# A change to a kernel

A Trainium2 kernel in raw Bass. Each change is traced through the code before it is run; then its result is given, and at the end why.

## The inputs

From the reference program:

~~~python
kernel_name = 'mk_gnn_preln_d2_gnn_r8_45eb65'
~~~

The reference program's inputs, by name, type and shape:

~~~text
x: float32 [12500, 64]
src: int32 [200000]
dst: int32 [200000]
edge_attr_64: float32 [200000, 64]
L0_gnn_W1l: float32 [64, 64]
L0_gnn_W1r: float32 [64, 64]
L0_gnn_b1: float32 [64]
L0_gnn_W2l: float32 [64, 64]
L0_gnn_W2r: float32 [64, 64]
L0_gnn_b2: float32 [64]
L1_gnn_W1: float32 [192, 64]
L1_gnn_b1: float32 [64]
L1_gnn_W2: float32 [64, 64]
L1_gnn_b2: float32 [64]
~~~

## The kernel

This version passes the check below. Parts that the changes do not touch are left out, as marked.

~~~python
from contextlib import ExitStack
import concourse.bass as bass
from concourse import mybir
P = 128
N = 12500
E = 200000
D = 64
D1 = D + 1
BT = 30
BE = BT * P
NB = -(-E // BE)
FULL = E // BE
REST = E - FULL * BE
W = P
W_SHIFT = 7
WINDOWS = N // W + 1
ROWS = WINDOWS * W
LAST = N - (WINDOWS - 1) * W
GW = 7
GROUPS = WINDOWS // GW
SW = 2 * W
SW_SHIFT = 8
SRC_WINDOWS = -(-N // SW)
GU = 7
# ... lines 25 to 31 left out
ET = 6
ES = BT // ET
SUB = ET * P
REST_P = REST // ET
REST_T = REST - REST_P * ET
LAG = 2
CH = 8
ZC = 1264
PT = 10
PIECES = BT // PT
AT = 9
QUAD = 4
SRC_COLS = -(-SRC_WINDOWS // QUAD) * QUAD
PARTS = 3
# ... lines 46 to 50 left out
AX = mybir.AxisListType.X
# ... lines 52 to 58 left out
class Own:
    def __init__(self, nc, own, name):
        self.nc, self.own, self.name, self.all = nc, own, name, []
    def tmp(self, s, shape, dt=F32):
        return self.own.enter_context(self.nc.sbuf_tensor(f"{self.name}_{s}", shape, dt))
    def psum(self, s, shape, dt=F32):
        return self.own.enter_context(self.nc.psum_tensor(f"{self.name}_{s}", shape, dt))
# ... lines 66 to 71 left out
    def sems(self, *names):
        return [self.sem(s) for s in names]
# ... lines 74 to 82 left out
def link(eng, ins, sem, value):
    ins.then_inc(sem, 1)
    eng.wait_ge(sem, value)
MANY = 1 << 20
# ... lines 87 to 96 left out
def wide(v, n, shape):
    return v.unsqueeze(n).to_broadcast(shape)
def quads(v):
    return v.rearrange("p (n q) -> p n q", q=QUAD)
def same_number(dve, hot, nodes, number, g):
    shape = [P, GU, SW // QUAD, QUAD]
    return dve.tensor_tensor(hot[:].rearrange("p u (n q) -> p u n q", q=QUAD), wide(quads(nodes), 1, shape),
                             wide(number[:, GU * g:GU * (g + 1), :], 2, shape), ALU.is_equal)
def norm_vector(dve, k, s, part_ready, between=None):
    n = WINDOWS // s.parts
    for i in range(s.parts):
        part = slice(i * n, (i + 1) * n)
# ... lines 109 to 114 left out
    for i in range(s.parts):
        part = slice(i * n, (i + 1) * n)
        dve.wait_ge(s.squared, i + 1)
        last = dve.tensor_reduce(s.var[:, part], s.square[:, part, :], AX, ALU.add)
# ... lines 119 to 140 left out
        self.step, self.centred, self.squared, self.var_ready, self.root_ready = o.sems("step", "centred", "squared", "var_ready", "root_ready")
def constants(nc, ctx, k):
    def sb(name, shape, dt=F32):
        return ctx.enter_context(nc.sbuf_tensor(name, shape, dt))
    def dram(name, shape, dt=F32):
        return nc.dram_tensor(name, shape, dt).ap()
    def sem(name):
        return ctx.enter_context(nc.semaphore(name))
    k.got_landed = several(NG, sem, "got_landed")
    k.missed_landed = {name: [sem(f"{name}_{what}_landed") for what in ("got", "other", "attr")] for name in ("missed1", "missed2", "missed3")}
    k.ident = sb("ident", [P, P])
    k.ident_b = sb("ident_b", [P, P], BF16)
    k.before_b, k.ones_b = sb("before_b", [P, P], BF16), sb("ones_b", [P, P], BF16)
# ... lines 154 to 159 left out
    k.conv_w = dram("conv_w", [2, D, 2 * D])
    k.conv_b = [sb(f"conv{i}_b", [P, D]) for i in (1, 2)]
    k.edge_attr_w = sb("edge_attr_w", [P, 2, D])
    k.edge_b1 = sb("edge_b1", [P, D])
# ... lines 164 to 176 left out
    k.parts_table = dram("parts_table", [ROWS, PARTS * D], BF16)
    k.ids = dram("ids", [2, NB, BE], I32)
    k.b_table = dram("b_table", [ROWS + SW, PARTS * D], BF16)
# ... lines 180 to 183 left out
def setup(nc, k, io):
    with ExitStack() as own:
# ... lines 186 to 194 left out
        conv_w = o.tmp("conv_w", [D, 2, 2 * D])
# ... lines 196 to 208 left out
        cleared, ids_cleared, x_cleared, masks, w_landed, dst_float, src_float, relative, ids_turned, ids_kept = o.sems(
            "cleared", "ids_cleared", "x_cleared", "masks", "w_landed", "dst_float", "src_float", "relative", "ids_turned", "ids_kept")
        blocks_made, blocks_stored, offset_landed, row_landed, zeros_stored, w_turned, step, d_rows_made, d_rows_stored = o.sems(
            "blocks_made", "blocks_stored", "offset_landed", "row_landed", "zeros_stored", "w_turned", "step", "d_rows_made", "d_rows_stored")
        conv_w_kept, conv_w_stored = o.sems("conv_w_kept", "conv_w_stored")
# ... lines 214 to 217 left out
        def _(sp):
            most = NB // 16 * 16
            def load_ids(name, to, landed):
                for part in (slice(0, most), slice(most, FULL)):
                    sp.dma_start(to[part], io[name][part.start * BE:part.stop * BE].rearrange("(q e) -> q e", e=BE)).then_inc(landed, 16)
                sp.dma_start(to[FULL:NB, 0:REST], io[name][FULL * BE:E].rearrange("(q e) -> q e", q=1)).then_inc(landed, 16)
            def store(to, of, stored):
                for part in (slice(0, most), slice(most, FULL), slice(FULL, NB)):
                    sp.dma_start(to[part], of[part]).then_inc(stored, 16)
# ... lines 227 to 234 left out
            sp.dma_start(k.x[0:LAST, WINDOWS - 1, :], io["x"][(WINDOWS - 1) * W:N, :]).then_inc(x_landed[-1], 16)
# ... lines 236 to 240 left out
            for to, v in ((k.blocks[0], first), (k.blocks[1], offset), (k.pieces[0], lowest), (k.pieces[1], beyond)):
                sp.dma_start(to.rearrange("(q a) -> q a", q=NB), v[:]).then_inc(blocks_stored, 16)
# ... lines 243 to 248 left out
            sp.dma_start(k.conv_w.rearrange("i d c -> d i c"), conv_w[:]).then_inc(conv_w_stored, 16)
# ... lines 250 to 257 left out
        def _(act):
            for i, name in enumerate(("L0_gnn_W1l", "L0_gnn_W1r", "L0_gnn_W2l", "L0_gnn_W2r")):
                act.dma_start(w_rows[:, i, :], io[name]).then_inc(w_landed, 16)
            w1 = io["L1_gnn_W1"]
            for to, name in ((k.conv_b[0], "L0_gnn_b1"), (k.conv_b[1], "L0_gnn_b2"), (k.edge_b1, "L1_gnn_b1")):
                act.dma_start(to[:], io[name].rearrange("(a d) -> a d", a=1).to_broadcast([P, D])).then_inc(w_landed, 16)
            act.dma_start(k.edge_out[0:D, :], io["L1_gnn_W2"]).then_inc(w_landed, 16)
            act.dma_start(k.edge_out[D:D1, :], io["L1_gnn_b2"].rearrange("(a d) -> a d", a=1)).then_inc(w_landed, 16)
# ... lines 266 to 268 left out
            act.dma_start(windows_of_rows(k.b_table[ROWS:ROWS + SW, :]), zeros[:]).then_inc(zeros_stored, 16)
            def keep_ids(i):
                for g in range(i * half, (i + 1) * half):
                    t0, t1 = tile_groups[g % half]
                    to = (dst_f, src_i)[g // half]
# ... lines 274 to 281 left out
        def _(pool):
# ... lines 283 to 288 left out
            pool.affine_select(out=k.ident[:], in_=k.ident[:], pattern=[[-1, P]], compare_op=ALU.not_equal, fill=1.0,
# ... lines 290 to 297 left out
            for j in range(ES):
                last = pool.tensor_scalar(d_rows[:, j * ET:(j + 1) * ET, :], ids_f[1][:, j * SUB:(j + 1) * SUB].rearrange("q (p t) -> q t p", t=ET),
                                          beyond_f[:, j:j + 1], None, ALU.subtract)
            last.then_inc(d_rows_made, 1)
        @block.tensor
        def _(pe):
            pe.wait_ge(masks, 3)
            pe.wait_ge(w_landed, 16 * 11)
            for i in range(4):
                mm = pe.transpose(w_ps[:, i, :], w_rows[:, i, :], k.ident[0:D, 0:D])
            mm.then_inc(w_turned, 1)
            for g in range(2 * half):
# ... lines 310 to 316 left out
                for t in range(t0, t1):
                    mm = pe.transpose(ids_ps[g % 2][:, t - t0, :], ids_f[1 - g // half].rearrange("q (j p t) -> q j t p", j=ES, t=ET)[:, t // ET, t % ET, :],
                                      k.ident[0:NB, 0:NB])
                mm.then_inc(ids_turned, 1)
        @block.vector
        def _(dve):
            dve.memset(ids[1][32:NB, REST:], N).then_inc(ids_cleared, 1)
            dve.memset(ids[0][32:NB, REST:], NONE * SW).then_inc(ids_cleared, 1)
            dve.memset(k.x[:, WINDOWS - 1, :], 0.0).then_inc(x_cleared, 1)
            dve.memset(zeros[:], 0.0)
            dve.memset(k.ident[:], 0.0)
            dve.memset(ones[:], 1.0)
            dve.memset(k.ones_b[:], 1.0)
# ... lines 330 to 338 left out
            dve.tensor_scalar(beyond_f[:], lowest_f[:], least_f[:, 0:1], None, ALU.subtract)
            dve.tensor_scalar(dst, dst, least_f[:, 0:1], 1.0, ALU.subtract, ALU.add).then_inc(relative, 1)
            dve.tensor_copy(lowest[:], lowest_f[:])
            dve.tensor_scalar(beyond[:], lowest_f[:], least_f[:, 0:1], None, ALU.subtract)
            link(dve, dve.tensor_copy(least[:], least_f[:]), step, 4)
            dve.tensor_scalar(first[:], least[:], W_SHIFT, None, ALU.arith_shift_right)
            dve.tensor_scalar(offset[:], least[:], W - 1, None, ALU.bitwise_and).then_inc(blocks_made, 1)
            def part_ready(i, part):
                for j, piece in enumerate(pieces):
                    if i == piece[0]:
                        dve.wait_ge(x_landed[j], 32 if j == len(pieces) - 1 else 16)
            def keep_weights():
                dve.wait_ge(w_turned, 1)
                dve.tensor_copy(conv_w[:].rearrange("d i c -> d (i c)"), w_ps[:, 0:4, :].rearrange("i s o -> i (s o)")).then_inc(conv_w_kept, 1)
                for to, mask in ((k.ident_b, k.ident), (k.before_b, ones)):
                    dve.tensor_copy(to[:], mask[:])
                dve.tensor_copy(k.iota_b[:], k.iota[:, 0:P])
                dve.tensor_scalar(k.nodes_b[:], k.iota[:], 1.0, None, ALU.add)
            norm_vector(dve, k, norm, part_ready, keep_weights)
            dve.wait_ge(ids_kept, half)
            dve.tensor_copy(k.dst_no, dst_f)
            dve.wait_ge(offset_landed, 32)
            link(dve, dve.tensor_scalar(reach[:], reach_i[:], float(W), float(SW), ALU.add, ALU.min), step, 5)
            to = dst_f.rearrange("p b (j t) -> p (b j) t", j=ES)
            link(dve, dve.tensor_tensor(to, to, wide(reach[:].rearrange("p b j -> p (b j)"), 2, [P, NB * ES, ET]), ALU.is_gt), step, 6)
            dve.wait_ge(ids_kept, 2 * half)
            link(dve, dve.tensor_scalar(window_i[:], src_i[:], SW_SHIFT, None, ALU.arith_shift_right), step, 7)
            dve.scalar_tensor_tensor(k.src_window, dst_f, float(NONE), window_i[:], ALU.mult, ALU.add)
# ... lines 367 to 373 stand in the diff
        cols = 2 * D if paired else weights.shape[-1]
# ... lines 375 to 387 stand in the diff
            own.callback(o.clear)
        block = own.enter_context(nc.Block())
        last = GROUPS - 1
        def rows_of(g, h):
            return k.parts[:, group(g)] if resident else rows[h][:]
        def staggered(eng, *stages):
            def body(g, h, used, n):
                for stage, lag in stages:
                    if n >= lag:
                        stage(g - lag, (h - lag) % 2, used + (h - lag) // 2, n if n == MANY else n - lag)
            in_rings(eng, GROUPS, 2, body, rounds=2)
            for late in range(1, 1 + max(lag for _, lag in stages)):
                for stage, lag in stages:
                    if lag >= late:
                        g = last + late - lag
                        stage(g, g % 2, g // 2, MANY)
        @block.vector
        def _(dve):
            def put(g, h, used, n):
                if n >= 2:
                    dve.wait_ge(turned, g - 1)
                feed(dve, stage[h][:, 0:GW, :], g, step).then_inc(staged, 1)
            def take(g, h, used, n):
                if not split:
                    dve.wait_ge(product, g + 1)
                    if n >= 2:
                        dve.wait_ge(stored[h], 16 * used)
# ... lines 415 to 430 stand in the diff
                staggered(dve, (put, 0), (third_part, 3), (take, 2))
        @block.tensor
        def _(pe):
            def turn(g, h, used, n):
                wait_alone(pe, staged, g + 1)
                if n >= 2:
                    wait_alone(pe, h_t_ready, g - 1)
                for i in range(turns):
                    of = stage[h][:, 2 * i:2 * i + 2, :].rearrange("p w d -> p (w d)") if paired else stage[h][:, i, :]
                    mm = pe.transpose(turn_ps[h][0:across, i, :], of, k.ident[:])
                mm.then_inc(turned, 1)
            def products(g, h, used, n):
# ... lines 443 to 454 stand in the diff
            staggered(pe, (turn, 1), (products, 2))
        @block.scalar
        def _(act):
            def turn_back(g, h, used, n):
                act.wait_ge(turned, g + 1)
                if n >= 2:
                    act.wait_ge(product, g - 1)
                act.activation(h_t[h][:], turn_ps[h][0:across, 0:turns, :], ACT.Relu if relu else ACT.Copy).then_inc(h_t_ready, 1)
            def first_part(g, h, used, n):
# ... lines 464 to 472 stand in the diff
            else:
                staggered(act, (turn_back, 1), (second_part, 3), (first_part, 2))
        if stored is None:
            return
        @block.sync
        def _(sp):
            to = windows_of_rows(out[0:(WINDOWS - 1) * W, :] if out is not None else table[0:ROWS, :])
            if paired:
                for part, w in weights:
                    for i in range(2):
                        sp.dma_start(both_w[i * D:(i + 1) * D, i, part], w).then_inc(w_landed, 16)
            def body(g, h, used, n):
                sp.wait_ge(rows_ready if split else kept, g + 1)
                if out is not None and isinstance(g, int) and g == last:
                    sp.dma_start(to[:, g * GW:WINDOWS - 1, :], rows[h][:, 0:GW - 1, :]).then_inc(stored[h], 16)
                    sp.dma_start(out[(WINDOWS - 1) * W:N, :], rows[h][0:LAST, GW - 1, :]).then_inc(stored[h], 16)
                else:
                    sp.dma_start(to[:, bass.ds(g * GW, GW), :], rows_of(g, h).rearrange("p w i d -> p w (i d)") if split else rows[h][:]).then_inc(stored[h], 16)
            for g in range(2):
                body(g, g, 0, g)
            with sp.Fori(1, GROUPS // 2 - 1) as i:
                for h in range(2):
                    body(2 * i + h, h, i, MANY)
            for g in (last - 1, last):
                body(g, g % 2, g // 2, MANY)
            for h in range(2):
                sp.wait_ge(stored[h], 16 * (GROUPS // 2) + (16 if out is not None and h == last % 2 else 0))
class Sorting:
    def __init__(self, k, o):
# ... lines 502 to 504 left out
        self.earlier, self.tile_rows = o.tmp("earlier", [BT, SRC_WINDOWS], BF16), o.tmp("tile_rows", [BT, BT, P], BF16)
# ... lines 506 to 513 left out
        self.numbered, self.member_made, self.planes_made, self.counted, self.earlier_kept, self.ranked, self.ranks_kept, self.chosen_made = o.sems(
            "numbered", "member_made", "planes_made", "counted", "earlier_kept", "ranked", "ranks_kept", "chosen_made")
        self.rank_taken, self.rank_kept, self.rank_spread, self.hot_made, self.scattered, self.slots_taken, self.row_turned, self.row_made = o.sems(
            "rank_taken", "rank_kept", "rank_spread", "slot_hot_made", "scattered", "slots_taken", "row_turned", "row_made")
        self.tables_made, self.row_stored, self.missed_summed, self.step = o.sems("tables_made", "row_stored", "missed_summed", "sort_step")
    def spread_numbers(self, act, c, h, n):
        if n >= 2:
            wait_alone(act, self.planes_made, c - 1)
        act.copy(self.number[h][:].rearrange("p i t q -> p (i t) q"),
                 wide(self.k.numbers[:, bass.ds(c, 1)].rearrange("p c i t -> p (c i t)"), 2, [P, 3 * BT, QUAD])).then_inc(self.numbered, 1)
    def members(self, dve, c, h, n):
        shape = [P, BT, SRC_COLS // QUAD, QUAD]
        dve.wait_ge(self.numbered, c + 1)
        dve.tensor_tensor(self.member[:].rearrange("p t (n q) -> p t n q", q=QUAD), wide(quads(self.k.iota_b[:, 0:SRC_COLS]), 1, shape),
                          wide(self.number[h][:, 0], 2, shape), ALU.is_equal).then_inc(self.member_made, 1)
    def plane(self, dve, c, h, n, i):
        shape = [P, BT, SRC_COLS // QUAD, QUAD]
# ... lines 531 to 534 left out
        made = dve.tensor_tensor(self.planes[:, :, i, :].rearrange("p t (n q) -> p t n q", q=QUAD), self.member[:].rearrange("p t (n q) -> p t n q", q=QUAD),
                                 wide(self.number[h][:, 1 + i], 2, shape), ALU.mult)
        if i:
            made.then_inc(self.planes_made, 1)
    def count(self, pe, c, n):
# ... lines 540 to 542 left out
        for t in range(BT):
            mm = pe.matmul(self.count_ps[0:BT, 0:SRC_WINDOWS], self.k.later_tile[:, BT - 1 - t:2 * BT - 1 - t], self.member[:, t, 0:SRC_WINDOWS],
                           start=(t == 0), stop=(t == BT - 1))
        mm.then_inc(self.counted, 1)
    def keep_earlier(self, act, c, n):
# ... lines 548 to 550 left out
        act.copy(self.earlier[:], self.count_ps[0:BT, 0:SRC_WINDOWS]).then_inc(self.earlier_kept, 1)
    def prefix(self, pe, c, n, j):
# ... lines 553 to 559 left out
        to = self.rank_ps[:, 0:PT * SRC_WINDOWS].rearrange("p (t w) -> p t w", w=SRC_WINDOWS)
        pe.matmul(to, self.k.before_b[:], self.member[:, j * PT:(j + 1) * PT, 0:SRC_WINDOWS], start=True, stop=False, skip_group_check=True)
        for t in tiles:
            mm = pe.matmul(to[:, t - j * PT, :], self.tile_rows[:, t, :], self.earlier[:], start=False, stop=(t == tiles[-1]), skip_group_check=True)
        mm.then_inc(self.ranked, 1)
    def keep_ranks(self, act, c, n, j):
# ... lines 566 to 568 left out
        act.copy(self.ranks[:, j * PT:(j + 1) * PT, :].rearrange("p t w -> p (t w)"), self.rank_ps[:, 0:PT * SRC_WINDOWS]).then_inc(self.ranks_kept, 1)
    def choose(self, dve, c, n):
        dve.wait_ge(self.ranks_kept, PIECES * c + PIECES)
        dve.tensor_tensor(self.ranks[:], self.ranks[:], self.member[:, :, 0:SRC_WINDOWS], ALU.mult).then_inc(self.chosen_made, 1)
    def sum_chosen(self, dve, c, n):
# ... lines 574 to 576 left out
        dve.tensor_reduce(self.rank[:], self.ranks[:], AX, ALU.add).then_inc(self.rank_taken, 1)
    def keep_rank(self, act, c):
        wait_alone(act, self.rank_taken, c + 1)
        act.copy(self.rank_of[:, bass.ds(c, 1), :].rearrange("p c t -> p (c t)"), self.rank[:]).then_inc(self.rank_kept, 1)
    def spread_rank(self, dve, c):
        dve.wait_ge(self.rank_taken, c + 1)
        dve.tensor_copy(self.rank_quads[:], wide(self.rank[:], 2, [P, BT, QUAD])).then_inc(self.rank_spread, 1)
    def slots(self, dve, c, n, j):
# ... lines 585 to 588 left out
        shape = [P, PT, P // QUAD, QUAD]
        dve.tensor_tensor(self.hot[:, j * PT:(j + 1) * PT, :].rearrange("p t (n q) -> p t n q", q=QUAD), wide(quads(self.k.iota_b[:]), 1, shape),
                          wide(self.rank_quads[:, j * PT:(j + 1) * PT, :], 2, shape), ALU.is_equal).then_inc(self.hot_made, 1)
    def scatter(self, pe, c, n, j):
# ... lines 593 to 597 left out
        to = self.slot_ps[:, 0:2 * SRC_WINDOWS].rearrange("p (i w) -> p i w", i=2)
        for t in range(j * PT, (j + 1) * PT):
            mm = pe.matmul(to, self.hot[:, t, :], self.planes[:, t, :, 0:SRC_WINDOWS], start=(t == 0), stop=(t == BT - 1))
        if j == PIECES - 1:
            mm.then_inc(self.scattered, 1)
# ... lines 603 to 607 left out
    def take_slots(self, act, c, n):
# ... lines 609 to 614 left out
        act.copy(k.slot_dst[:, bass.ds(c, 1), :].rearrange("p c w -> p (c w)"), self.slot_ps[:, SRC_WINDOWS:2 * SRC_WINDOWS]).then_inc(self.slots_taken, 1)
    def take_row(self, act, c, n):
# ... lines 617 to 619 left out
        act.copy(self.row[:], self.row_ps[0:SRC_WINDOWS, 0:P]).then_inc(self.row_made, 1)
# ... lines 621 to 629 left out
        for i, part in enumerate((slice(0, n), slice(n, NB))):
# ... lines 631 to 646 left out
def conv(nc, k, name, sorting):
    with ExitStack() as own:
        o = Own(nc, own, name)
        cols = D1 if sorting else D
        fetched = [1 + g % 2 for g in range(NG)]
        steps = [[(u, min(u + 2, GU - n)) for u in range(0, GU - n, 2)] for n in fetched]
# ... lines 653 to 661 left out
        rows = several(bufs, o.tmp, "rows", [P, 2, PARTS * D + 2], BF16)
# ... lines 663 to 665 left out
        zero_made, zeros_stored = (None, None) if sorting else o.sems("zero_made", "zeros_stored")
        wide_cols = PARTS * D + (1 if sorting else 0)
        rows_ps, sums = several(banks, o.psum, "rows_ps", [P, 512]), pair(o.psum, "sums", [P, 512])
        got, index = [o.tmp(f"got{g}", [P, n, PARTS * D + 2], BF16) for g, n in enumerate(fetched)], pair(o.tmp, "index", [P, NG, FETCHED], U32)
        got_landed, done = k.got_landed, 0 if sorting else NB
        index_made, rows_numbered = o.sems("index_made", "rows_numbered")
# ... lines 672 to 677 left out
        moved_ps = s.slot_ps[:, 256:512] if sorting else o.psum("moved_ps", [P, 512])[:, 256:512]
        landed = several(NG, o.sem, "landed")
        begun, hot_t_made, hot_d_made, expanded, copied, reduced, summed, dst_ready, moved, added = o.sems(
            "begun", "hot_t_made", "hot_d_made", "expanded", "copied", "reduced", "summed", "dst_ready", "moved", "added")
        own.callback(o.clear)
        block = own.enter_context(nc.Block())
        ahead = 2 if sorting else 0
# ... lines 685 to 702 left out
        def sorts(b, lag):
            return sorting and (not isinstance(b, int) or 0 <= b + lag < NB)
        @block.sync
        def _(sp):
            def load(b, n):
                if sorting:
# ... lines 709 to 716 left out
            if not sorting:
                sp.wait_ge(zero_made, 1)
                to = k.sorted.rearrange("(p r) d -> p (r d)", p=P)
                for i in range(RB * RING_ROWS * D // P // ZC):
                    sp.dma_start(to[:, i * ZC:(i + 1) * ZC], zero[:]).then_inc(zeros_stored, 16)
            with sp.Fori(1, NB) as b:
                load(b, MANY)
            if not sorting:
                sp.wait_ge(zeros_stored, 16 * (RB * RING_ROWS * D // P // ZC))
        @block.gpsimd
        def _(pool):
            pool.memset(k.acc[:], 0.0).then_inc(begun, 1)
            if sorting:
                pool.tensor_copy(s.tile_rows[:], wide(k.ident_b[0:BT, 0:BT], 2, [BT, BT, P])).then_inc(s.tables_made, 1)
            else:
                pool.memset(zero[:], 0.0).then_inc(zero_made, 1)
            def number_rows(b, h, n):
                if n >= 2:
                    wait_alone(pool, reduced, NG * (b - 1))
                wait_alone(pool, s.slots_taken, b + 1)
                units = k.slot_src[:, bass.ds(b, 1), :].rearrange("p b (g u) -> p (b g) u", u=GU)[:, :, GU - FETCHED:GU]
                pool.tensor_tensor(row_no[:], units, k.first_row[:], ALU.add).then_inc(rows_numbered, 1)
                wait_alone(pool, rows_numbered, b + 1)
                pool.tensor_copy(index[h][:], row_no[:]).then_inc(index_made, 1)
            def fetch(b, h, n):
                if sorting:
                    number_rows(b, h, n)
                wait_alone(pool, index_made, b + 1)
                for g in range(NG):
                    if n >= 1:
                        wait_alone(pool, reduced, NG * (b - 1) + g + 1)
                    for f in range(fetched[g]):
                        at = FETCHED - fetched[g] + f
                        pool.indirect_dma_start(got[g][:, f, 0:PARTS * D], None, k.parts_table, bass.IndirectOffsetOnAxis(ap=index[h][:, g, at:at + 1], axis=0)).then_inc(got_landed[g], 16)
            if sorting:
                pool.wait_ge(begun, 2)
            for b in range(2):
                fetch(b, b, b)
            with pool.Fori(1, NB // 2) as i:
# ... lines 756 to 763 stand in the diff
                g, (u0, u1) = i // ns, steps[i // ns][i % ns]
                if i % ns == 0:
                    pe.wait_ge(hot_t_made, NG * b + g + 1)
                if n >= 1 or i >= 2:
                    pe.wait_ge(copied, bs * b + i - 1)
                for u in range(u0, u1):
                    at = (u - u0) * PARTS * D
                    for v in range(2):
                        mm = pe.matmul(rows_ps[(bs * h + i) % banks][:, at:at + PARTS * D], hot_t[home[g]][:, v, u * P:(u + 1) * P],
                                       k.parts[:, 2 * (GU * g + u) + v].rearrange("p i d -> p (i d)"), start=(v == 0), stop=(v == 1))
                mm.then_inc(expanded, 1)
            def reduce(b, h, n, i):
                g, (u0, u1) = i // ns, steps[i // ns][i % ns]
                if i % ns == 0:
                    pe.wait_ge(hot_d_made, NG * b + g + 1)
                if i == 0 and n >= 2:
                    pe.wait_ge(summed, b - 1)
                here = [(u, rows[i % bufs][:, u - u0, 0:wide_cols]) for u in range(u0, u1)]
                if i % ns == ns - 1 and fetched[g]:
                    pe.wait_ge(got_landed[g], 16 * fetched[g] * (done + b + 1))
                    here += [(GU - fetched[g] + f, got[g][:, f, 0:wide_cols]) for f in range(fetched[g])]
                for u, row in here:
                    for v in range(2):
                        mm = pe.matmul(sums[h][:, v * wide_cols:(v + 1) * wide_cols], hot_d[home[g]][:, u, v * P:(v + 1) * P], row,
                                       start=(i == 0 and u == 0 and v == 0), stop=(i == bs - 1 and u == GU - 1), skip_group_check=True)
                if i % ns == ns - 1:
                    mm.then_inc(reduced, 1)
            def move(b, n):
# ... lines 792 to 794 left out
                to = [moved_ps[:, v * cols:(v + 2) * cols] for v in range(2)]
                of = block_sum[:, :, 0:cols]
                pe.matmul(to[0].rearrange("p (v d) -> p v d", v=2), moved_to[:, 0:P], of, start=True, stop=False, skip_group_check=True)
                pe.matmul(to[1].rearrange("p (v d) -> p v d", v=2), moved_to[:, P:SW], of, start=False, stop=True, skip_group_check=True).then_inc(moved, 1)
# ... lines 799 to 839 left out
            if sorting:
                s.sum_missed(pe)
        @block.scalar
        def _(act):
            act.wait_ge(begun, 2)
            def copy_rows(b, h, i):
                n = steps[i // ns][i % ns][1] - steps[i // ns][i % ns][0]
                act.wait_ge(expanded, bs * b + i + 1)
                act.copy(rows[i % bufs][:, 0:n, 0:PARTS * D], rows_ps[(bs * h + i) % banks][:, 0:n * PARTS * D].rearrange("p (u d) -> p u d", u=n)).then_inc(copied, 1)
            def take_dst(b, h, n):
# ... lines 850 to 853 left out
                act.copy(dst_of[h][:], wide(k.slot_dst[:, bass.ds(b, 1), :].rearrange("p b w -> p (b w)"), 2, [P, SRC_WINDOWS, QUAD])).then_inc(dst_ready, 1)
                if not sorting:
# ... lines 856 to 859 left out
                    act.copy(index[h][:], row_of[:, bass.ds(b, 1)].rearrange("p b g f -> p (b g) f")).then_inc(index_made, 1)
# ... lines 861 to 891 left out
        def _(dve):
            for r in rows + got:
                last = dve.memset(r[:], 1.0)
            last.then_inc(begun, 1)
            def make_hot(b, h, n, g):
# ... lines 897 to 901 left out
                for v in range(2):
                    last = dve.tensor_scalar(hot_t[hot][:, v, 0:n_cols], slot_row[lane[g]][:, 0:n_cols], k.node_of[:, v:v + 1], None, ALU.is_equal)
                last.then_inc(hot_t_made, 1)
# ... lines 905 to 908 left out
                same_number(dve, hot_d[hot], k.nodes_b[:] if sorting else nodes_ps[:, 0:SW // 2].bitcast(BF16), dst_of[h], g).then_inc(hot_d_made, 1)
            def take(b, h, n):
# ... lines 911 to 915 left out
                dve.tensor_reduce(block_sum[:, :, 0:D], both[:, :, 0:PARTS * D].rearrange("p v (i d) -> p v d i", i=PARTS), AX, ALU.add).then_inc(summed, 1)
            def add(b, n):
# ... lines 918 to 922 left out
                dve.tensor_tensor(part, part, moved_ps[:, 0:3 * cols].rearrange("p (v d) -> p v d", v=3), ALU.add).then_inc(added, 1)
# ... lines 924 to 967 left out
def sum_edges(nc, k, edge_attr):
    with ExitStack() as own:
        o = Own(nc, own, "edge")
        acc, sub = k.acc, ET * D
        attr, dst_row, rows = (several(ES, o.tmp, s, shape, dt) for s, shape, dt in (("attr", [P, sub], F32), ("dst_row", [P, ET * P], BF16), ("rows", [P, ET, D], F32)))
# ... lines 973 to 979 left out
        left = pair(o.tmp, "left", [P, GW, D])
        parts = several(max(home) + 1, o.tmp, "parts", [P, GU, PARTS, D1], BF16)
        src_of = pair(o.tmp, "src_of", [P, SRC_WINDOWS, QUAD], BF16)
        attr_ps, rows_ps, nodes_ps = o.psum("attr_ps", [P, 4, P]), o.psum("rows_ps", [P, CH, D]), o.psum("nodes_ps", [P, 512])
# ... lines 984 to 986 left out
        turned, attr_ready, hot_b_made, product, rows_ready, index_made = o.sems("turned", "attr_ready", "hot_b_made", "product", "rows_ready", "index_made")
        split, a_first, a_second, src_ready, rest_landed, nodes_kept = o.sems("split", "a_first", "a_second", "src_ready", "rest_landed", "nodes_kept")
        hot_t_made, expanded, totaled, first_made, left_made, second_made, third_made, summed, added = o.sems(
# ... lines 990 to 992 left out
        def in_turn(eng, slot, step=None, blocks=2):
# ... lines 994 to 1021 left out
        def one_on(b, n, j):
            if j >= ES:
                to = (b + 1, n if n == MANY else n + 1, 0)
            else:
                to = (b, n, j + 1)
            return to if j != ES - 1 and j <= ES and placed(to[0], to[2]) else None
        @block.sync
        def _(sp):
            last = edge_attr[FULL * BE:FULL * BE + REST_P * ET, :].rearrange("(p t) d -> p (t d)", t=ET)
            rest = edge_attr[FULL * BE + REST_P * ET:E, :].rearrange("(p t) d -> p (t d)", p=1)
# ... lines 1032 to 1065 left out
        def _(pool):
            def slot(b, h, n, j):
# ... lines 1068 to 1075 left out
                used = REST_P + 1 if isinstance(b, int) and b == NB - 1 else P
# ... lines 1077 to 1083 left out
        def _(pe):
            pe.sem_inc(expanded, NG)
            pe.sem_inc(summed, 2 * NG)
            def turn(b, n, j):
# ... lines 1088 to 1091 left out
                for i in range(ET // 2):
                    mm = pe.transpose(attr_ps[:, i, :], attr[j][:, i * P:(i + 1) * P], k.ident[:])
                mm.then_inc(turned, 1)
            def products(b, n, j):
                q = ES * b + j
                to = home_of_part[j]
# ... lines 1098 to 1104 left out
                for t in range(ET):
                    for i in range(PARTS):
                        mm = pe.matmul(rows_ps[:, t, :], hot_b[to][:, t * P:(t + 1) * P], b_win[j][:, i * D:(i + 1) * D],
                                       start=False, stop=(t == ET - 1 and i == PARTS - 1), skip_group_check=True)
                mm.then_inc(product, 1)
            def expand(b, j):
# ... lines 1111 to 1113 left out
                for u in range(GU):
                    for v in range(2):
                        for i in range(PARTS):
                            mm = pe.matmul(a_ps[at][:, u, :], hot_t[at][:, v, u * P:(u + 1) * P], k.parts[:, 2 * (GU * j + u) + v, i, :],
                                           start=(v == 0 and i == 0), stop=(v == 1 and i == PARTS - 1))
                mm.then_inc(expanded, 1)
            def sum_up(b, g):
                number, at = NG * b + g, home[g]
                pe.wait_ge(third_made, number + 1 + NG + 1)
                for w in range(2 * GU):
# ... lines 1124 to 1126 left out
                    to = sums[half][:, (w % GU) * D1:(w % GU + 1) * D1]
                    for i in range(PARTS):
                        n = D1 if i == 0 else D
                        mm = pe.matmul(to[:, 0:n], hot[at][:, u, v * P:(v + 1) * P], parts[at][:, u, i, 0:n], start=(i == 0), stop=(i == PARTS - 1), skip_group_check=True)
# ... lines 1131 to 1148 left out
        def _(act):
# ... lines 1150 to 1155 left out
            def rest(b, n, j):
# ... lines 1157 to 1161 left out
            def first_part(b, g):
# ... lines 1163 to 1166 left out
            def second_part(b, g):
# ... lines 1168 to 1203 left out
        def _(dve):
# ... lines 1205 to 1228 left out
            def make_hot_t(b, g):
# ... lines 1230 to 1232 left out
                for v in range(2):
                    last = dve.tensor_scalar(hot_t[at][:, v, :], slot_row[g][:], k.node_of[:, v:v + 1], None, ALU.is_equal)
# ... lines 1235 to 1264 left out
            def slot(b, h, n, j):
# ... lines 1266 to 1286 left out
                if n == 1 and j == NG - 1:
                    dve.wait_ge(split, 2 * GROUPS)
# ... lines 1289 to 1296 left out
def add_missed(nc, k, name, io, table, cols, edges):
    with ExitStack() as own:
# ... lines 1299 to 1305 left out
        attr_t, rest, row = o.tmp("attr_t", [D, P]), o.tmp("rest", [P, D]), o.tmp("row", [P, D1])
# ... lines 1307 to 1309 left out
        table_stored, tables_made, ids_landed, ids_taken, index_made = o.sems("table_stored", "tables_made", "ids_landed", "ids_taken", "index_made")
        got_landed, other_landed, attr_landed = k.missed_landed[name]
        rows_taken = o.sem("rows_taken")
        turned, attr_ready, attr_product, spread_made, product, cleared, added, counted, step = o.sems(
# ... lines 1314 to 1320 left out
        def _(sp):
            with missing(sp):
                sp.dma_start(windows_of_rows(table), k.parts[:].rearrange("p w i d -> p w (i d)")).then_inc(table_stored, 16)
                sp.wait_ge(table_stored, 16)
                with sp.Fori(0, 2) as part:
                    with sp.Fori(0, NB) as b:
                        sp.wait_ge(ids_taken, part * NB + b + 1)
                        for i, to in enumerate((src_i, dst_i)):
                            sp.dma_start(to[:].rearrange("p (j t) -> p j t", j=ES), k.ids[i, bass.ds(b, 1), :].rearrange("a (j p t) -> (a p) j t", j=ES, t=ET)).then_inc(ids_landed, 16)
        @block.gpsimd
        def _(pool):
            with missing(pool):
# ... lines 1333 to 1335 left out
                with pool.Fori(0, 2) as part:
                    with pool.Fori(0, NB) as b:
                        number = part * NB + b
                        wait_alone(pool, index_made, number + 1)
                        for t in range(BT):
                            wait_alone(pool, rows_taken, number * BT + t + 1)
                            pool.indirect_dma_start(got[:].rearrange("p i d -> p (i d)"), None, table, bass.IndirectOffsetOnAxis(ap=row_no[:, t:t + 1], axis=0)).then_inc(got_landed, 16)
                            if edges:
                                pool.indirect_dma_start(other[:].rearrange("p i d -> p (i d)"), None, k.b_table, bass.IndirectOffsetOnAxis(ap=other_no[:, t:t + 1], axis=0)).then_inc(other_landed, 16)
                                pool.indirect_dma_start(attr[:, 0:D], None, io["edge_attr_64"], bass.IndirectOffsetOnAxis(ap=attr_no[:, t:t + 1], axis=0)).then_inc(attr_landed, 16)
        @block.tensor
        def _(pe):
            with missing(pe):
                with pe.Fori(0, 2) as part:
                    wait_alone(pe, cleared, part + 1)
                    with pe.Fori(0, NB) as b:
                        for t in range(BT):
                            tile = (part * NB + b) * BT + t
                            if edges:
                                pe.wait_ge(attr_landed, tile * 16 + 16)
                                pe.transpose(attr_ps[:, 0:P], attr[:], k.ident[:]).then_inc(turned, 1)
# ... lines 1357 to 1359 left out
                            for i, bank in enumerate(banks):
                                mm = pe.matmul(bank[:, 0:per_bank * cols], hot_node[:], spread[:, i * per_bank:(i + 1) * per_bank, :].rearrange("p w d -> p (w d)"),
                                               start=False, stop=False, skip_group_check=True)
                            mm.then_inc(product, 1)
        @block.vector
        def _(dve):
            with missing(dve):
# ... lines 1367 to 1371 left out
                with dve.Fori(0, 2) as part:
                    for bank in banks:
                        last = dve.memset(bank[:], 0.0)
                    last.then_inc(cleared, 1)
                    with dve.Fori(0, NB) as b:
# ... lines 1377 to 1381 left out
                        dve.tensor_scalar(attr_no[:], edge_no[:], block_start[:, bass.ds(b, 1)], float(E - 1), ALU.add, ALU.min).then_inc(index_made, 1)
                        link(dve, dve.tensor_scalar(real[:], src_i[:], N, None, ALU.is_lt), step, done + 1)
                        link(dve, dve.scalar_tensor_tensor(missed[:], k.place[:, bass.ds(b, 1), :].rearrange("p b t -> p (b t)"), float(SLOTS), real[:], ALU.is_ge, ALU.mult), step, done + 2)
# ... lines 1385 to 1390 left out
                        for t in range(BT):
                            tile, at = number * BT + t, done + 6 + per_tile * t
                            dve.wait_ge(got_landed, tile * 16 + 16)
                            link(dve, dve.tensor_tensor(rest[:], got[:, 1, :], got[:, 2, :], ALU.add), step, at + 1)
                            link(dve, dve.tensor_tensor(row[:, 0:D], rest[:], got[:, 0, :], ALU.add), step, at + 2)
                            if edges:
                                dve.wait_ge(other_landed, tile * 16 + 16)
                                link(dve, dve.tensor_tensor(rest[:], other[:, 1, :], other[:, 2, :], ALU.add), step, at + 3)
                                link(dve, dve.tensor_tensor(rest[:], rest[:], other[:, 0, :], ALU.add), step, at + 4)
                                link(dve, dve.tensor_tensor(row[:, 0:D], row[:, 0:D], rest[:], ALU.add), step, at + 5)
# ... lines 1401 to 1404 left out
                                link(dve, dve.tensor_tensor(row[:, 0:D], row[:, 0:D], attr_ps[:, P:P + D], ALU.add), step, at + 7)
# ... lines 1406 to 1409 left out
                            dve.tensor_scalar(hot_node[:], k.iota[:, 0:P], key_node[:, t:t + 1], missed[:, t:t + 1], ALU.is_equal, ALU.mult)
                            link(dve, dve.tensor_scalar(hot_window[:], k.iota[:, bass.ds(part * half, half)], key_window[:, t:t + 1], None, ALU.is_equal), step, at + 9)
                            dve.tensor_tensor(spread[:], wide(row[:, 0:cols], 1, [P, half, cols]), wide(hot_window[:], 2, [P, half, cols]), ALU.mult).then_inc(spread_made, 1)
                            dve.wait_ge(product, tile + 1)
                            dve.sem_inc(step, 1)
                    for i, bank in enumerate(banks):
                        to = k.acc[:, bass.ds(part * half + i * per_bank, per_bank), 0:cols]
                        last = dve.tensor_tensor(to, to, bank[:, 0:per_bank * cols].rearrange("p (w d) -> p w d", d=cols), ALU.add)
                    link(dve, last, added, part + 1)
            if cols == D1:
                link(dve, dve.tensor_scalar(k.inv_count[:], k.acc[:, 0:WINDOWS, D], 1.0, None, ALU.max), counted, 1)
                dve.reciprocal(k.inv_count[:], k.inv_count[:])
def second_norm(nc, k, acc):
    with ExitStack() as own:
        o = Own(nc, own, "norm1")
        norm, mean_ready, x_ready = Norm(k, o), o.sem("mean_ready"), o.sem("x_ready")
        block = own.enter_context(nc.Block())
        @block.vector
        def _(dve):
            def part_ready(i, part):
                dve.wait_ge(mean_ready, i + 1)
                link(dve, dve.tensor_tensor(k.x[:, part, :], k.x[:, part, :], norm.square[:, part, :], ALU.add), x_ready, i + 1)
            norm_vector(dve, k, norm, part_ready)
        @block.gpsimd
        def _(pool):
            n = WINDOWS // norm.parts
            for i in range(norm.parts):
                part = slice(i * n, (i + 1) * n)
                pool.tensor_tensor(norm.square[:, part, :], acc[:, part, 0:D], wide(k.inv_count[:, part], 2, [P, n, D]), ALU.mult).then_inc(mean_ready, 1)
        @block.scalar
        def _(act):
            norm_scalar(act, k, norm)
def group(g):
    return bass.ds(g * GW, GW)
def program(nc, io, out):
    k = Core()
    shape = [P, GW, D]
    with ExitStack() as ctx:
        constants(nc, ctx, k)
# ... lines 1449 to 1458 stand in the diff
        def keep_x(dve, part, g, rows, step):
            return dve.tensor_tensor(k.x[:, group(g), :], k.x[:, group(g), :], part, ALU.add)
        def feed_sums(dve, stage, g, step):
            return dve.tensor_copy(stage[:], acc[:, group(g), :])
        def keep_out(dve, part, g, rows, step):
            link(dve, dve.tensor_tensor(rows[:], part, wide(k.inv_count[:, group(g)], 2, shape), ALU.mult), step, g + 1)
            return dve.tensor_tensor(rows[:], rows[:], k.x[:, group(g), :], ALU.add)
        with ExitStack() as own:
            k.own = own.enter_context(nc.sbuf_tensor("own_part", [P, WINDOWS, D], F32))
            k.numbers = own.enter_context(nc.sbuf_tensor("numbers", [P, NB, 3, BT], BF16))
# ... lines 1469 to 1484 stand in the diff
INS = ["x", "src", "dst", "edge_attr_64", "L0_gnn_W1l", "L0_gnn_W1r", "L0_gnn_b1", "L0_gnn_W2l", "L0_gnn_W2r", "L0_gnn_b2",
       "L1_gnn_W1", "L1_gnn_b1", "L1_gnn_W2", "L1_gnn_b2"]
def kernel(**inputs):
    import numpy as np
    import concourse.bacc as bacc
    from concourse import mybir as mb
    from concourse.bass_utils import run_bass_kernel_spmd
    nc = bacc.Bacc("TRN2", target_bir_lowering=False, num_devices=1)
    arrays, io = {}, {}
    for name in INS:
        a = np.ascontiguousarray(inputs[name])
        arrays[f"in_{name}"] = a
        io[name] = nc.dram_tensor(f"in_{name}", a.shape, mb.dt.from_np(a.dtype), kind="ExternalInput").ap()
    out = nc.dram_tensor("out_0", (N, D), mb.dt.float32, kind="ExternalOutput").ap()
    program(nc, io, out)
    r = run_bass_kernel_spmd(nc, [arrays], core_ids=[0])
    return r.results[0]["out_0"]
~~~

## The check

Each version is built for the chip and then run in the instruction-level simulator with its race detector on. The run must end, and the outputs must be finite and agree with the reference within bounds. A version can fail by a data race, a semaphore race, a deadlock, NaN or inf, wrong values, a read of memory that it has not written, or a refusal by the build. The simulator fills memory that was never written with NaN and refuses most reads of bytes that still belong to an earlier tile. The race detector takes semaphore waits and drains, with what follows from them, as order. Queue order serves between TensorE's matmuls and transposes, except in the row-tile case below; on another engine it does not order a compute instruction's write after an earlier compute instruction's read, whatever the distance. It also counts as data races, when nothing orders them, two engines on one PSUM bank and 32-partition quadrant, reads included; two matmuls from different row tiles of one tiling mode into one bank and quadrant; and two Pool instructions in which different Q7 cores both read or both write the same 16 partitions, the cores being counted from each operand's start partition. A wait on an engine's compute instruction covers its earlier compute instructions. Most reads of SBUF or PSUM bytes last written under another tensor's name are refused, padding included.

## Change 1, to the kernel above

~~~diff
--- before.py
+++ after.py
@@ -367,7 +367,7 @@
             link(dve, dve.tensor_scalar(src_i[:], src_i[:], SW - 1, None, ALU.bitwise_and), step, 8)
             dve.tensor_scalar(k.src_no, src_i[:], 1, None, ALU.add)
             dve.tensor_scalar(k.shift_to[:], offset_i[:], k.part_no[:, 0:1], None, ALU.add)
-def project(nc, k, name, depth, weights, feed, relu, table, keep, steps=False, out=None, resident=False):
+def project(nc, k, name, depth, weights, feed, relu, table, keep, steps=False, out=None, resident=False, bias=None, own_part=None):
     with ExitStack() as own:
         o = Own(nc, own, name)
         paired = depth == D
@@ -375,13 +375,16 @@
         turns, across = (GW // 2 + 1, P) if paired else (GW, depth)
         stage, h_t = pair(o.tmp, "stage", [P, 2 * turns if paired else GW, depth]), pair(o.tmp, "h_t", [across, turns, P])
         both_w, w_landed = (o.tmp("both_w", [P, 2, cols]), o.sem("w_landed")) if paired else (None, None)
+        if paired:
+            bias_left, bias_parts, bias_rows = o.tmp("bias_left", [PARTS, D]), o.tmp("bias_parts", [PARTS, PARTS, D], BF16), o.tmp("bias_rows", [PARTS, 2, 2, D], BF16)
+            bias_step, bias_made = o.sems("bias_step", "bias_made")
         split = resident or table is not None
         if not resident:
             rows = pair(o.tmp, "rows", [P, GW, PARTS, D], BF16) if split else pair(o.tmp, "rows", [P, GW, D])
         left = pair(o.tmp, "left", [P, GW, D]) if split else (None, None)
         turn_ps, rows_ps = pair(o.psum, "turn_ps", [P, turns if paired else GW + 1, P]), pair(o.psum, "rows_ps", [P, GW + 1, P])
         staged, turned, h_t_ready, product, kept = o.sems("staged", "turned", "h_t_ready", "product", "kept")
-        first_ready, second_ready, rows_ready = o.sems("first_ready", "second_ready", "rows_ready") if split else (None, None, None)
+        first_ready, left_made, second_ready, rows_ready = o.sems("first_ready", "left_made", "second_ready", "rows_ready") if split else (None, None, None, None)
         step = o.sem("step") if steps else None
         stored = pair(o.sem, "stored") if table is not None or not resident else None
         if resident:
@@ -415,16 +418,34 @@
                     keep(dve, rows_ps[h][:, 0:GW, 0:cols], g, rows[h], step).then_inc(kept, 1)
                     return
                 dve.wait_ge(first_ready, g + 1)
-                dve.tensor_tensor(left[h][:], rows_ps[h][:, 0:GW, 0:D], rows_of(g, h)[:, :, 0, :], ALU.subtract)
-                keep(dve, rows_ps[h][:, 0:GW, D:cols], g, None, step).then_inc(kept, 1)
+                dve.tensor_tensor(left[h][:], rows_ps[h][:, 0:GW, 0:D], rows_of(g, h)[:, :, 0, :], ALU.subtract).then_inc(left_made, 1)
+                if own_part is None:
+                    keep(dve, rows_ps[h][:, 0:GW, D:cols], g, None, step).then_inc(kept, 1)
             def third_part(g, h, used, n):
                 dve.wait_ge(second_ready, g + 1)
                 dve.tensor_tensor(rows_of(g, h)[:, :, 2, :], left[h][:], rows_of(g, h)[:, :, 1, :], ALU.subtract).then_inc(rows_ready, 1)
+            def make_bias():
+                rest = bias[0:PARTS, :]
+                for i in range(PARTS):
+                    link(dve, dve.tensor_copy(bias_parts[:, i, :], rest), bias_step, 2 * i + 2)
+                    if i < PARTS - 1:
+                        link(dve, dve.tensor_tensor(bias_left[:], rest, bias_parts[:, i, :], ALU.subtract), bias_step, 2 * i + 3)
+                        rest = bias_left[:]
+                for i in range(PARTS):
+                    to = bias_rows[:, 0, 1, :]
+                    if i == 0:
+                        made = dve.tensor_scalar(to, bias_parts[:, i, :], k.ident[0:PARTS, i:i + 1], None, ALU.mult)
+                    else:
+                        made = dve.scalar_tensor_tensor(to, bias_parts[:, i, :], k.ident[0:PARTS, i:i + 1], to, ALU.mult, ALU.add)
+                    link(dve, made, bias_step, 2 * PARTS + 1 + i)
+                dve.tensor_copy(bias_rows[:, 1, 1, :], bias_rows[:, 0, 1, :]).then_inc(bias_made, 1)
             if paired:
                 dve.memset(both_w[0:D, 1, :], 0.0)
                 dve.memset(both_w[D:P, 0, :], 0.0)
                 for s in stage:
                     dve.memset(s[:, GW, :], 0.0)
+                link(dve, dve.memset(bias_rows[:], 0.0), bias_step, 1)
+                make_bias()
             if not split:
                 staggered(dve, (put, 0), (take, 2))
             else:
@@ -443,12 +464,15 @@
                 pe.wait_ge(h_t_ready, g + 1)
                 if n == 0 and paired:
                     pe.wait_ge(w_landed, 32 * len(weights))
+                    pe.wait_ge(bias_made, 1)
                 if n >= 2:
-                    pe.wait_ge(kept, g - 1)
+                    pe.wait_ge(kept if own_part is None else left_made, g - 1)
                 for i in range(turns):
                     if paired:
                         m = min(2, GW - 2 * i)
-                        mm = pe.matmul(rows_ps[h][:, 2 * i:2 * i + m, :], h_t[h][:, i, :], both_w[:, 0:m, :], start=True, stop=True)
+                        to = rows_ps[h][:, 2 * i:2 * i + m, :]
+                        pe.matmul(to, h_t[h][:, i, :], both_w[:, 0:m, :], start=True, stop=False)
+                        mm = pe.matmul(to, k.ones_b[0:PARTS, :], bias_rows[:, 0:m].rearrange("i m c d -> i m (c d)"), start=False, stop=True)
                     else:
                         mm = pe.matmul(rows_ps[h][:, i, 0:cols], h_t[h][:, i, :], weights[:], start=True, stop=True)
                 mm.then_inc(product, 1)
@@ -464,9 +488,12 @@
                 act.wait_ge(product, g + 1)
                 if n >= 2 and not resident:
                     act.wait_ge(stored[h], 16 * used)
-                act.copy(rows_of(g, h)[:, :, 0, :], rows_ps[h][:, 0:GW, 0:D]).then_inc(first_ready, 1)
+                last = act.copy(rows_of(g, h)[:, :, 0, :], rows_ps[h][:, 0:GW, 0:D])
+                if own_part is not None:
+                    last = act.copy(own_part[:, group(g), :], rows_ps[h][:, 0:GW, D:cols])
+                last.then_inc(first_ready, 1)
             def second_part(g, h, used, n):
-                act.wait_ge(kept, g + 1)
+                act.wait_ge(left_made, g + 1)
                 act.copy(rows_of(g, h)[:, :, 1, :], left[h][:]).then_inc(second_ready, 1)
             if not split:
                 staggered(act, (turn_back, 1))
@@ -756,8 +783,6 @@
                 for h in range(2):
                     fetch(2 * i + h, h, MANY)
             fetch(NB - 1, (NB - 1) % 2, MANY)
-            if not sorting:
-                pool.tensor_tensor(k.x[:], k.x[:], wide(k.conv_b[1][:], 1, [P, WINDOWS, D]), ALU.add)
         @block.tensor
         def _(pe):
             def expand(b, h, n, i):
@@ -1449,10 +1474,6 @@
         acc = k.acc
         def feed_norm(dve, stage, g, step):
             return dve.scalar_tensor_tensor(stage[:], k.centred[:, group(g), :], 0.0, wide(k.rstd[:, group(g)], 2, shape), ALU.max, ALU.mult)
-        def keep_own(bias):
-            def keep(dve, part, g, rows, step):
-                return dve.tensor_tensor(k.own[:, group(g), :], part, wide(bias[:], 1, shape), ALU.add)
-            return keep
         def feed_mean(dve, stage, g, step):
             link(dve, dve.tensor_tensor(stage[:], acc[:, group(g), 0:D], wide(k.inv_count[:, group(g)], 2, shape), ALU.mult), step, g + 1)
             return dve.tensor_tensor(stage[:], stage[:], k.own[:, group(g), :], ALU.add)
@@ -1469,16 +1490,16 @@
             k.src_window, k.src_no, k.dst_no = (k.numbers[:, :, i, :] for i in range(3))
             with nc.sbuf_tensor("centred", [P, WINDOWS, D], F32) as k.centred:
                 setup(nc, k, io)
-                project(nc, k, "conv1_in", D, [(slice(0, 2 * D), k.conv_w[0])], feed_norm, False, k.parts_table, keep_own(k.conv_b[0]), resident=True)
+                project(nc, k, "conv1_in", D, [(slice(0, 2 * D), k.conv_w[0])], feed_norm, False, k.parts_table, None, resident=True, bias=k.conv_b[0], own_part=k.own)
             conv(nc, k, "conv1", True)
             add_missed(nc, k, "missed1", io, k.parts_table, D1, False)
-            project(nc, k, "conv2_in", D, [(slice(0, 2 * D), k.conv_w[1])], feed_mean, True, k.parts_table, keep_x, steps=True, resident=True)
+            project(nc, k, "conv2_in", D, [(slice(0, 2 * D), k.conv_w[1])], feed_mean, True, k.parts_table, keep_x, steps=True, resident=True, bias=k.conv_b[1])
             conv(nc, k, "conv2", False)
             add_missed(nc, k, "missed2", io, k.parts_table, D, False)
             with nc.sbuf_tensor("centred2", [P, WINDOWS, D], F32) as k.centred:
                 second_norm(nc, k, acc)
                 k.own = acc[:].rearrange("p w d -> p (w d)")[:, 0:WINDOWS * D].rearrange("p (w d) -> p w d", d=D)
-                project(nc, k, "edge_in", D, [(slice((1 - i) * D, (2 - i) * D), io["L1_gnn_W1"][i * D:(i + 1) * D, :]) for i in range(2)], feed_norm, False, k.b_table, keep_own(k.edge_b1))
+                project(nc, k, "edge_in", D, [(slice((1 - i) * D, (2 - i) * D), io["L1_gnn_W1"][i * D:(i + 1) * D, :]) for i in range(2)], feed_norm, False, k.b_table, None, bias=k.edge_b1, own_part=k.own)
         sum_edges(nc, k, io["edge_attr_64"])
         add_missed(nc, k, "missed3", io, k.parts_table, D1, True)
         project(nc, k, "edge_out", D1, k.edge_out, feed_sums, False, None, keep_out, steps=True, out=out)
~~~

### Trace

1. The hunks, in order.
 - `project` gains `bias` and `own_part`.
 - Paired calls gain SBUF `bias_left` [3,64] fp32, `bias_parts` [3,3,64] bf16, `bias_rows` [3,2,2,64] bf16, and semaphores `bias_step`, `bias_made`.
 - Split calls gain semaphore `left_made`.
 - On VectorE, `take` increments `left_made` on the subtraction and calls `keep` only without `own_part`; `make_bias` and a memset run before the rings.
 - On TensorE, `products` waits on `bias_made`, then on `left_made` or `kept`, and adds a K=3 matmul into `rows_ps`.
 - On ScalarE, `first_part` also copies columns D:2D into `own_part`; `second_part` waits on `left_made`.
 - The Pool addition of `k.conv_b[1]` to `k.x` goes, `keep_own` goes, and three calls change.

2. Is the `bias_step` count consistent? The memset link is 1. In the first loop, i=0 gives 2 and 3, i=1 gives 4 and 5, i=2 gives 6. The second loop gives 2*3+1+i = 7, 8, 9. Nine increments meet nine waits in sequence, each by the engine that incremented. The plain `tensor_copy` that follows increments `bias_made` to 1, and TensorE waits for 1. The count closes.

3. Are the bias bytes right? `bias[0:PARTS, :]` is three partitions, each holding the broadcast bias b. Part 0 is bf16(b), the remainder goes to `bias_left`, part 1 is its bf16, and part 2 the last remainder. Updating `bias_left` in place is elementwise, and every dependent pair has a link between. Then row p becomes the sum over i of `bias_parts[p,i]` times `k.ident[p,i]`, which is part p alone, exact in bf16. It lands in `bias_rows[:, 0, 1, :]`, columns 64:128 of window 0, and is copied to window 1. Columns 0:64 stay zero from the memset. A ones matmul over three partitions sums the parts back to b to about 24 bits. The pointer scalar is fp32 [3,1], which the Trainium skill's VectorE page allows beside a bf16 stream. Both tensor inputs start at partition 0.

4. Who wrote the sources? `k.conv_b` and `k.edge_b1` are loaded in setup by the loop over three names; TensorE there waits `16 * 11` on `w_landed`, and the old `keep_own` read the first of them in this same block. `k.ones_b` is filled by `dve.memset(k.ones_b[:], 1.0)`, and `k.ident` is made in setup. All keep their own names.

5. Does the two-matmul group survive in PSUM? `rows_ps[h]` is [128,8,128] fp32, 4 KiB, two banks. For i=0 the output is windows 0:2, 256 columns; i=1 takes windows 2:4 of the same bank; i=2 opens the second bank; i=3 has m = min(2, 7-6) = 1. Each trip issues start=True/stop=False, then start=False/stop=True on the same output. The start of i=1 clears the bits of the whole bank, i=0's included. The PSUM page warns that this ruins an open group, but i=0's second matmul has already been issued, and matmuls complete in program order, so its sum is finished. Data is not cleared. Window 7 is unwritten, and readers take 0:GW only.

6. Are the added operands legal? `bias_rows[:, 0:m].rearrange("i m c d -> i m (c d)")` is [3,m,128], contiguous in c and d, matching `to` [128,m,128]. The stationary `k.ones_b[0:PARTS, :]` is [3,128], giving 128 output partitions. Both operands of this matmul are bf16, both of the other are fp32, and accumulation is fp32. Could the K=3 and K=128 matmuls conflict as row tiles? Both start at row 0, so they are not separate row tiles of one tiling mode; queue order serves. `prefix` likewise adds a 30-partition matmul onto a 128-partition one.

7. Could TensorE overwrite `rows_ps` while it is read? For conv1 and edge_in, `products(g)` waits for `left_made` at least g-1, so `take(g-2)` has finished. That take waited on `first_ready` g-1, which ScalarE now increments on its second copy, covering both copies. At g=2 the values are 1 and 1; at g=13, 12 and 12. ScalarE reads before `first_ready`, VectorE after it, so the two never share a bank at once. For conv2 TensorE still waits on `kept`, incremented by `keep_x`, the last PSUM read. ScalarE released earlier by `left_made` reads only `left` in SBUF, and its next `first_part` uses the other pair of banks.

8. With `keep` gone, what orders VectorE's rewrite of `left[h]` in `take(g)` after its own read in `third_part(g-2)`? The stage order is put, third_part (lag 3), take (lag 2). In trip g+1, `third_part(g-2)` precedes `take(g-1)`, which makes `left_made` g. `second_part(g-1)` on ScalarE waits for that value, which covers the earlier VectorE read, then makes `second_ready` g. In trip g+2, `third_part(g-1)` waits for `second_ready` g ahead of `take(g)`. With g=5: `left_made` 5, then `second_ready` 5, then the write. ScalarE's own read of `left[h]` in `second_part(g-2)` is earlier still. The removed `kept` wait is thus replaced.

9. Does any wait lose its increments? In conv1 and edge_in nothing increments `kept`; TensorE picks `left_made`, sync waits on `rows_ready` as `split` holds, and ScalarE waits on `left_made`. In edge_out split is False, so four Nones unpack into four names, `own_part` is None, and TensorE and sync use `kept`. In conv2 the last `kept` has no direct wait, but `third_part(13)` follows it and sync waits for that `rows_ready`. No cycle appears: `make_bias` needs nothing from TensorE.

10. Is `own_part` safe? conv1 passes the `own_part` tensor; edge_in passes the view of `acc`, which second_norm's block has finished reading. `feed_norm` reads `centred` and `rstd`, not `acc`. VectorE waits on every `first_ready`, so the last copy is covered before the block ends. `group(g)` uses ScalarE's own loop value.

11. Is the bias counted once? conv1 has it in `k.own`, edge_in in its columns 64:128, where `(1 - 0) * D` puts weight 0. conv2 formerly added `conv_b[1]` to `k.x` on Pool; `keep_x` now adds `part`, bias included, and nothing prints between that needs it absent. Pool's last work in conv2 is then the fetches, each awaited by TensorE.

12. Space grows by 256 + 384 + 512 = 1152 bytes per partition and three semaphores; the totals are in lines left out.

13. Nothing found fails. The riskiest access is the rewrite of `left[h]` and `rows_ps[h]` after `kept` was dropped; `act.wait_ge(left_made, g + 1)` followed by `dve.wait_ge(second_ready, g + 1)` closes the first, and `last.then_inc(first_ready, 1)` with TensorE's `left_made` wait the second. The forecast is a pass, with residual doubt over unseen space and builder checks.

Verdict before the run: it passes the check (chance of passing: 88 in 100).

### Result

The version passed the check. It also gave the right result on a Trainium2 chip.

## Why change 1 passed

A near version failed with a data race:

~~~text
PsumBankConflict: PSUM bank conflict (core 0): DVE READ(conv1_in_rows_ps0) and the earlier Activation READ(conv1_in_rows_ps0) both use PSUM bank 2, partitions 0-31, and nothing orders them: the earlier instruction is Activation instruction #32 and engine DVE is only synchronized with Activation instructions through #31.
Prior Instruction I-672 : ACT TensorCopy out=[dt.float32@own_part_set:[[6272, 128], [1, 448]]] in=[dt.float32@conv1_in_rows_ps0_set+64:[[1024, 128], [128, 7], [1, 64]]]  update:S[conv1_in_kept]++1
[cut]
~~~

From that version to this one:

~~~diff
--- before.py
+++ after.py
@@ -467,7 +467,5 @@
                     pe.wait_ge(bias_made, 1)
                 if n >= 2:
-                    pe.wait_ge(kept, g - 1)
-                    if split:
-                        pe.wait_ge(left_made, g - 1)
+                    pe.wait_ge(kept if own_part is None else left_made, g - 1)
                 for i in range(turns):
                     if paired:
@@ -491,7 +489,8 @@
                 if n >= 2 and not resident:
                     act.wait_ge(stored[h], 16 * used)
-                act.copy(rows_of(g, h)[:, :, 0, :], rows_ps[h][:, 0:GW, 0:D]).then_inc(first_ready, 1)
-            def keep_part(g, h, used, n):
-                act.copy(own_part[:, group(g), :], rows_ps[h][:, 0:GW, D:cols]).then_inc(kept, 1)
+                last = act.copy(rows_of(g, h)[:, :, 0, :], rows_ps[h][:, 0:GW, 0:D])
+                if own_part is not None:
+                    last = act.copy(own_part[:, group(g), :], rows_ps[h][:, 0:GW, D:cols])
+                last.then_inc(first_ready, 1)
             def second_part(g, h, used, n):
                 act.wait_ge(left_made, g + 1)
@@ -500,6 +499,5 @@
                 staggered(act, (turn_back, 1))
             else:
-                keeps = ((keep_part, 2),) if own_part is not None else ()
-                staggered(act, (turn_back, 1), (second_part, 3), (first_part, 2), *keeps)
+                staggered(act, (turn_back, 1), (second_part, 3), (first_part, 2))
         if stored is None:
             return
~~~

The riskiest place is one PSUM bank read by two engines. In conv1 and edge_in, ScalarE copies both halves of `rows_ps[h]`, and VectorE then subtracts from the same banks. The pass rests on `last.then_inc(first_ready, 1)`: it sits on the second copy when `own_part` is given, and a wait on a compute instruction covers that engine's earlier compute instructions. VectorE's `dve.wait_ge(first_ready, g + 1)` therefore covers both reads.

The near version put `first_ready` on the first copy and moved the second into `keep_part`, which incremented `kept`; VectorE had no wait on it. Its message fits. I-672 writes `own_part` from `conv1_in_rows_ps0`, updates `conv1_in_kept`, and is Activation #32, while VectorE was synchronized only through #31. The DVE instruction is not named; likely it is the subtraction in `take`, and #31 is likely the first copy.

The rule is the PSUM page's: two engines on one bank and quadrant collide, reads against reads included. The message applies it.

`left_made`, at g - 1, also protects the next write: `take(g - 2)` follows both copies. The rewrite of `left[h]` is held by the round trip `left_made` g, then `second_ready` g, waited for in `third_part(g-1)` before `take(g)`.

The trace in hindsight. Step 7 decided it: `first_ready` on the second copy covers both ScalarE reads, so VectorE never reads beside them. Step 8 closed the other real risk, the reuse of `left[h]` after `kept` went. Recounted, 1 + 5 + 3 = 9 `bias_step` increments, 14 groups and 256 + 384 + 512 = 1152 bytes all agree. Step 12 left the space total to unprinted lines, and the pass settles that doubt and the one over builder checks. The right result on the chip supports the two-matmul group of step 5.

To carry over. When a change adds a second ScalarE read of a PSUM bank that VectorE also reads, check that each of ScalarE's reads is ordered against VectorE's, here by putting the increment that VectorE waits for on the last of ScalarE's reads, since reads collide too.
